# A change to a kernel

A Trainium2 kernel in raw Bass. Each change is traced through the code before it is run; then its result is given, and at the end why.

## The inputs

The reference program's inputs, by name, type and shape:

~~~text
x: float32 [12500, 128]
src: int32 [412500]
dst: int32 [412500]
edge_attr_50: float32 [412500, 50]
edge_weight: float32 [412500]
L0_gnn_W1: float32 [128, 128]
L0_gnn_b1: float32 [128]
L0_gnn_W2: float32 [128, 128]
L0_gnn_b2: float32 [128]
L1_gnn_lin1_w: float32 [128, 128]
L1_gnn_nn_w1: float32 [128, 50]
L1_gnn_nn_b1: float32 [128]
L1_gnn_nn_w2: float32 [128, 128]
L1_gnn_nn_b2: float32 [128]
L1_gnn_lin2_w: float32 [128, 128]
L1_gnn_lin2_b: float32 [128]
~~~

## The kernel

This version passes the check below. Parts that the changes do not touch are left out, as marked.

~~~python
from contextlib import ExitStack
import concourse.bass as bass
from concourse import mybir
D = 128
P = 128
# ... lines 6 to 16 stand in the diff
T = -(-E // TE)
EPAD = T * TE
NGRP = -(-T // P)
# ... lines 20 to 26 stand in the diff
CUTOFF = 10.0
PI = 3.141592653589793
LN2 = 0.6931471805599453
SURE = 40.0
def edge_network_kernel(nc, x_rows, x_cols, src_cols, dst_cols, w_cols, src_rows, dst_rows,
                        attr_cols, W1, b1, W2, b2, lin1T, nn1T, nn2T, nnb2, lin2T, lin2b, out):
    f32, i32, i16, bf16 = mybir.dt.float32, mybir.dt.int32, mybir.dt.int16, mybir.dt.bfloat16
    ALU = mybir.AluOpType
    ACT = mybir.ActivationFunctionType
    AX = mybir.AxisListType
    ds = bass.ds
    ctx = ExitStack()
    with ctx:
        def sb(name, shape, dt):
            return ctx.enter_context(nc.sbuf_tensor(name, shape, dt))
        def sem(name):
            return ctx.enter_context(nc.semaphore(name))
# ... lines 44 to 47 left out
        x1_d = nc.dram_tensor("x1_d", [NPAD, D], f32, kind="Internal").ap()
        h1_parts = nc.dram_tensor("h1_parts", [NPAD, 3 * D], bf16, kind="Internal").ap()
        spare = nc.dram_tensor("spare", [32, 16], f32, kind="Internal").ap()
        tabs = [nc.dram_tensor(f"sum_table{k}", [TROWS, D], f32, kind="Internal").ap()
# ... lines 52 to 60 left out
        ident = sb("ident", [P, P], f32)
# ... lines 62 to 65 left out
        eps = sb("eps", [P, 1], f32)
        half = sb("half", [P, 1], f32)
        ones3 = sb("ones3", [3, P], bf16)
        bias3 = {n: sb(f"bias3_{n}", [3, HE], bf16) for n in ("b2", "nnb2", "lin2b")}
        zero = sb("zero", [P, 512], f32)
        w_sb = {n: sb(f"w_{n}", [P, D], f32) for n in ("W1", "W2", "lin1T", "nn2T", "lin2T")}
        nn1 = sb("nn1", [GAUSS + 1, D], f32)
        b1c = sb("b1c", [P, 1], f32)
        bank = [ctx.enter_context(nc.psum_tensor(f"bank{i}", [P, 512], f32)) for i in range(8)]
        with ExitStack() as c0:
            def sb0(name, shape, dt):
                return c0.enter_context(nc.sbuf_tensor(name, shape, dt))
# ... lines 78 to 92 left out
            with nc.Block() as block:
                @block.sync
                def _(sp):
# ... lines 96 to 121 left out
                def _(act):
                    act.dma_start(cols_i[:, 0, :], src_cols).then_inc(s_cols, 16)
                    act.dma_start(cols_i[:, 1, :], dst_cols).then_inc(s_cols, 16)
                    act.dma_start(wgt[:, :], w_cols).then_inc(s_cols, 16)
                    for i, v in enumerate((b2, nnb2, lin2b)):
                        act.dma_start(brow[0:1, i, :], v).then_inc(s_brow, 16)
                    act.wait_ge(s_cols, 48)
                    nc.scalar.activation(srcf[:, :], cols_i[:, 0, :], ACT.Copy).then_inc(s_fin, 1)
                    nc.scalar.activation(dstf[:, :], cols_i[:, 1, :], ACT.Copy).then_inc(s_fin, 1)
                @block.gpsimd
                def _(pool):
# ... lines 133 to 152 left out
                def _(dve):
# ... lines 154 to 159 left out
                    at = 2 * NGRP
# ... lines 161 to 174 left out
                    hi, mid, lo = (bpart[0:1, k, :, 0, :] for k in range(3))
# ... lines 176 to 190 left out
        with ExitStack() as c1:
            def sb1(name, shape, dt):
                return c1.enter_context(nc.sbuf_tensor(name, shape, dt))
            aggT = sb1("aggT", [D, NPAD], f32)
            with ExitStack() as c2:
                def sb2(name, shape, dt):
                    return c2.enter_context(nc.sbuf_tensor(name, shape, dt))
# ... lines 198 to 207 left out
                summed = sem("summed")
# ... lines 209 to 213 left out
                passed, scat_set, hot_set = sem("passed_pool"), sem("repeats_kept"), sem("hot_set")
                with nc.Block() as block:
                    @block.sync
                    def _(sp):
                        sp.dma_start(aggT[:, :], x_cols).then_inc(x_loaded, 16)
                        jobs = TileTable(sp, "sp0", nwin)
                        with sp.Fori(0, T) as t:
                            windows = jobs.windows()
                            with sp.Fori(0, windows):
                                j = jobs.number()
                                jobs.read_ahead(t)
                                for h in range(2):
                                    sp.wait_ge(dups_done, freed(j, h))
                                    sp.dma_start(srcb[h][:, :], src16[ds(t, 1), h * HE:(h + 1) * HE]
                                                 .broadcast_to([P, HE])).then_inc(srcb_ready[h], 16)
                                jobs.step()
                        sp.wait_ge(x_loaded, 16)
                    @block.scalar
                    def _(act):
# ... lines 233 to 253 left out
                    def _(pool):
# ... lines 255 to 273 left out
                    def _(pe):
# ... lines 275 to 293 left out
                    def _(dve):
# ... lines 295 to 300 left out
                        with dve.Fori(0, T) as t:
# ... lines 302 to 304 left out
                            with dve.Fori(0, windows):
# ... lines 306 to 322 left out
                                for s in range(SUB):
# ... lines 324 to 326 left out
                                    ins = dve.scalar_tensor_tensor(eq[s][:, :], srcb[h][:, o:o + P], srcf[:, ds(here + s, 1)], tri[:, :],
# ... lines 328 to 346 left out
            layer1_nodes(nc, sem, lambda n, s, d: c5.enter_context(nc.sbuf_tensor(n, s, d)), x1_d, tabs, w_sb["lin2T"],
                         bias3, ones3, ident, eps, zero, spare, bank, out)
def done(c, h):
    return 2 * c + h + CREDIT + 1
def freed(c, h):
    return 2 * c + h + CREDIT - 1
class TileTable:
    def __init__(self, engine, name, nwin, base=None):
        self.engine, self.nwin, self.base = engine, nwin, base
# ... lines 356 to 361 left out
    def windows(self):
        self.engine.reg_mov(self.count, self.next_count)
        if self.base is not None:
            self.engine.reg_mov(self.node, self.next_node)
        return self.engine.snap(self.count, min_val=1, max_val=-(-N // WIN))
    def number(self):
        return self.engine.snap(self.job, min_val=0, max_val=MAXJOBS)
    def first_node(self):
        return self.engine.snap(self.node, min_val=0, max_val=NPAD - WIN)
    def read_ahead(self, t):
        self.engine.reg_load(self.next_count, self.nwin[0:1, bass.ds(t + 1, 1)])
        if self.base is not None:
            self.engine.reg_load(self.next_node, self.base[0:1, bass.ds(t + 1, 1)])
    def step(self):
        self.engine.reg_add(self.job, self.job, 1)
        if self.base is not None:
            self.engine.reg_add(self.node, self.node, WIN)
def prime(engine, spare, semaphore, zero):
    engine.dma_start(spare, zero[0:1, 0:16]).then_inc(semaphore, 16)
# ... lines 381 to 531 stand in the diff
    turns = sbuf("turns", [P, T * SUB], f32)
    u = sbuf("u", [P, T * SUB], f32)
    half_pi = sbuf("half_pi", [P, 1], f32)
    steps, sined = sem("c_steps"), sem("c_sined")
    magic = 1.5 * 2.0 ** 23
    with nc.Block() as block:
        @block.vector
        def _(dve):
            dve.memset(half_pi[:, :], PI / 2).then_inc(steps, 1)
            dve.tensor_scalar(turns[:, :], wgt[:, :], 1.0 / (2 * CUTOFF), magic, ALU.mult, ALU.add).then_inc(steps, 1)
            dve.wait_ge(steps, 2)
            dve.tensor_scalar(turns[:, :], turns[:, :], magic, -2 * CUTOFF, ALU.subtract, ALU.mult).then_inc(steps, 1)
            dve.wait_ge(steps, 3)
            dve.tensor_tensor(u[:, :], wgt[:, :], turns[:, :], ALU.add).then_inc(steps, 1)
            dve.wait_ge(steps, 4)
            dve.scalar_tensor_tensor(u[:, :], u[:, :], -1.0, u[:, :], ALU.mult, ALU.max).then_inc(steps, 1)
            dve.wait_ge(steps, 5)
            dve.tensor_scalar(turns[:, :], srcf[:, :], spare_row[:, 0:1], -1.0, ALU.subtract, ALU.mult).then_inc(steps, 1)
            dve.wait_ge(steps, 6)
            dve.scalar_tensor_tensor(turns[:, :], repeats[:, :], 1.0, turns[:, :], ALU.min, ALU.mult).then_inc(steps, 1)
            dve.wait_ge(steps, 7)
            dve.tensor_tensor(scat[:, :], turns[:, :], srcf[:, :], ALU.add)
            dve.wait_ge(sined, 1)
            dve.tensor_tensor(wgt[:, :], u[:, :], u[:, :], ALU.mult)
        @block.scalar
        def _(act):
            act.wait_ge(steps, 5)
            nc.scalar.activation(u[:, :], u[:, :], ACT.Sin, bias=half_pi[:, 0:1], scale=-PI / (2 * CUTOFF)).then_inc(sined, 1)
def layer1_edges(nc, sem, sbuf, src16, dst16, attr_cols, h1_parts, tabs, srcf, wgt, scat, basef, base, nwin,
                 pidx, spare_row, half, ones3, zero, spare, bias3, nn1, nn2T, bank):
    f32, i32, i16, bf16 = mybir.dt.float32, mybir.dt.int32, mybir.dt.int16, mybir.dt.bfloat16
    ALU, ACT, ds = mybir.AluOpType, mybir.ActivationFunctionType, bass.ds
# ... lines 564 to 569 left out
    hid = [sbuf(f"hid{h}", [P, HE], f32) for h in range(2)]
    filt = [sbuf(f"filt{h}", [P, HE], f32) for h in range(2)]
    ohT = [sbuf(f"ohT{h}", [P, HE], bf16) for h in range(2)]
    same = [sbuf(f"same{s}", [P, P], f32) for s in range(SUB)]
    rows = [sbuf(f"rows{h}", [P, HE], f32) for h in range(2)]
    sidx_next = [sbuf(f"sidx_next{h}", [P, HALF], i32) for h in range(2)]
    sidx = [sbuf(f"sidx{h}", [P, HALF], i32) for h in range(2)]
    rel0 = sbuf("rel0", [P, 1], f32)
    attr_in, dstb_in, srcb_in, h1w_in = ([sem(f"{n}_in{h}") for h in range(2)] for n in ("attr", "dstb", "srcb", "h1w"))
    z1_set, z2_set, taken = sem("z1_set"), sem("z2_set"), sem("taken_set")
    exp1, ln1 = sem("exp1"), sem("ln1")
    exp2, ln2 = sem("exp2"), sem("ln2")
    oh_set, same_set, hid_set = sem("oh_set"), sem("same_set"), sem("hid_set")
    filt_set, msg_set = sem("filt_set"), sem("msg_set")
# ... lines 584 to 590 stand in the diff
        def _(sp):
            jobs = TileTable(sp, "sp1", nwin, base)
            with sp.Fori(0, T) as t:
                windows = jobs.windows()
                with sp.Fori(0, windows):
                    j = jobs.number()
                    node = jobs.first_node()
                    for h in range(2):
                        wait_apart(sp, z1_set, freed(j, h), passed_sp)
                        sp.dma_start(attr[h][:, :], attr_cols[:, ds(t * TE + h * HE, HE)]).then_inc(attr_in[h], 16)
                        wait_apart(sp, oh_set, freed(j, h), passed_sp)
                        sp.dma_start(dstb[h][:, :], dst16[ds(t, 1), h * HE:(h + 1) * HE].broadcast_to([P, HE])).then_inc(dstb_in[h], 16)
                        wait_apart(sp, same_set, freed(j, h), passed_sp)
                        sp.dma_start(srcb[h][:, :], src16[ds(t, 1), h * HE:(h + 1) * HE].broadcast_to([P, HE])).then_inc(srcb_in[h], 16)
                        wait_apart(sp, taken, freed(j, h), passed_sp)
                        sp.dma_start(h1w[h][0:WIN, :], h1_parts[ds(node, WIN), 0:2 * D]).then_inc(h1w_in[h], 16)
                        sp.dma_start(h1w[h][WIN:P, 0:D], h1_parts[ds(node, WIN), 2 * D:3 * D]).then_inc(h1w_in[h], 16)
                    jobs.read_ahead(t)
                    jobs.step()
        @block.tensor
        def _(pe):
# ... lines 612 to 615 left out
            def take_h1(j, h):
                pe.wait_ge(oh_set, done(j, h))
                pe.wait_ge(h1w_in[h], 32 * (j + 1))
                pe.wait_ge(msg_set, freed(j, h))
                for s in range(HALF):
                    nc.tensor.matmul(bank[4 + h][:, s * P:s * P + P], ohT[h][:, s * P:s * P + P],
                                     h1w[h][:, 0:D], start=True, stop=False)
                    ins = nc.tensor.matmul(bank[4 + h][:, s * P:s * P + P], ohT[h][0:WIN, s * P:s * P + P],
                                           h1w[h][0:WIN, D:2 * D], start=False, stop=True)
                ins.then_inc(taken, 1)
            def second_layer(j, h):
# ... lines 627 to 629 left out
                for s in range(HALF):
                    ins = nc.tensor.matmul(bank[2 + h][:, s * P:s * P + P], hid[h][:, s * P:s * P + P], nn2T[:, :],
                                           start=False, stop=(s == HALF - 1))
                ins.then_inc(z2_set, 1)
            def merge_before(j, h):
                pe.wait_ge(msg_set, freed(j, h))
                pe.wait_ge(rows_set, freed(j - 1, h))
                for s in range(HALF):
                    ins = nc.tensor.matmul(bank[6 + h][:, s * P:s * P + P], same[h * HALF + s][:, :],
# ... lines 639 to 661 left out
            end = jobs.number()
            merge_before(end, 0)
            merge_before(end, 1)
        @block.scalar
        def _(act):
            def soften(j, h, z, buf, made, used, s_exp, s_ln):
                act.wait_ge(made, done(j, h))
                act.wait_ge(used, freed(j, h))
                nc.scalar.activation(buf[:, :], z[:, :], ACT.Exp).then_inc(s_exp, 1)
                act.wait_ge(s_exp, done(j, h))
                nc.scalar.activation(buf[:, :], buf[:, :], ACT.Ln, bias=half[:, 0:1]).then_inc(s_ln, 1)
            def soften1(j, h):
                soften(j, h, bank[h], soft1[h], z1_set, hid_set, exp1, ln1)
            def soften2(j, h):
# ... lines 676 to 682 stand in the diff
                nc.scalar.activation(rows[h][:, :], bank[6 + h][:, :], ACT.Copy).then_inc(rows_set, 1)
            def stash_rows(j, h, here):
                act.wait_ge(sidx_set, freed(j, h))
                nc.scalar.activation(sidx_next[h][:, :], scat[:, ds(here + h * HALF, HALF)], ACT.Copy).then_inc(stash_set, 1)
            nc.scalar.preload_act_table_set("natural_log_exp_and_others")
            for s in (exp1, ln1):
                act.sem_inc(s, CREDIT)
            for s in (exp2, ln2):
                act.sem_inc(s, CREDIT - 1)
            for s in (rows_set, sidx_set, stash_set):
                act.sem_inc(s, CREDIT - 2)
            for h in range(2):
                nc.scalar.activation(sidx_next[h][:, :], spare_row[:, 0:1].broadcast_to([P, HALF]), ACT.Copy).then_inc(stash_set, 1)
# ... lines 696 to 712 left out
            end = jobs.number()
            soften2(end - 1, 1)
            rows_before(end, 0)
            rows_before(end, 1)
        @block.gpsimd
        def _(pool):
# ... lines 719 to 734 stand in the diff
                with pool.Fori(0, windows):
                    j = jobs.number()
                    scatter_before(j, 0)
                    jobs.read_ahead(t)
                    scatter_before(j, 1)
                    jobs.step()
# ... lines 741 to 748 stand in the diff
                dve.wait_ge(dstb_in[h], 16 * (j + 1))
                dve.wait_ge(taken, freed(j, h))
                dve.tensor_single_scalar(ohT[h][:, :], dstb[h][:, :], rel0[:, 0:1], ALU.is_equal).then_inc(oh_set, 1)
            def equal_src(j, h, here):
                dve.wait_ge(srcb_in[h], 16 * (j + 1))
                dve.wait_ge(merged, freed(j, h))
                for s in range(HALF):
                    at = ds(here + h * HALF + s, 1)
                    ins = dve.tensor_scalar(same[h * HALF + s][:, :], srcb[h][:, s * P:s * P + P], srcf[:, at], wgt[:, at],
                                            ALU.is_equal, ALU.mult)
                ins.then_inc(same_set, 1)
            def hidden(j, h):
                dve.wait_ge(ln1, done(j, h))
                dve.wait_ge(z2_set, freed(j, h))
                dve.scalar_tensor_tensor(hid[h][:, :], soft1[h][:, :], SURE, bank[h][:, :], ALU.min, ALU.max).then_inc(hid_set, 1)
            def message(j, h, merges):
                dve.wait_ge(ln2, done(j, h))
# ... lines 766 to 779 left out
            with dve.Fori(0, T) as t:
# ... lines 781 to 784 left out
                dve.tensor_tensor(rel0[:, :], pidx[:, :], basef[:, ds(t, 1)], ALU.add).then_inc(rel_set, 1)
                with dve.Fori(0, windows):
# ... lines 787 to 791 left out
                    message(j - 1, 1, freed(j - 1, 1))
# ... lines 793 to 795 left out
                    dve.wait_ge(oh_set, done(j, 1))
                    dve.tensor_single_scalar(rel0[:, :], rel0[:, :], float(WIN), ALU.add).then_inc(rel_set, 1)
                    equal_src(j, 1, here)
                    message(j, 0, freed(j, 0))
                    jobs.step()
# ... lines 801 to 891 stand in the diff
    import numpy as np
    import concourse.bacc as bacc
    from concourse.bass_utils import run_bass_kernel_spmd
    x, src, dst, attr, w = (np.asarray(a) for a in (x, src, dst, edge_attr_50, edge_weight))
    pad = EPAD - E
    src = np.concatenate([src, np.arange(N, N + pad, dtype=src.dtype)])
    dst = np.concatenate([dst, np.full(pad, N - 1, dst.dtype)])
    w = np.concatenate([w, np.zeros(pad, w.dtype)])
    xp = np.zeros((NPAD, D), x.dtype)
    xp[:N] = x
    at = np.zeros((1 + GAUSS, EPAD), attr.dtype)
    at[0] = 1
    at[1:, :E] = attr.T
    def cols(a):
        return np.ascontiguousarray(a.reshape(T * SUB, P).T)
    row = lambda a: np.asarray(a).reshape(1, D)
    tr = lambda a: np.ascontiguousarray(np.asarray(a).T)
    ins = {
# ... lines 910 to 922 left out
~~~

## The check

Each version is built for the chip and then run in the instruction-level simulator with its race detector on. The run must end, and the outputs must be finite and agree with the reference within bounds. A version can fail by a data race, a semaphore race, a deadlock, NaN or inf, wrong values, a read of memory that it has not written, or a refusal by the build. The simulator fills memory that was never written with NaN and refuses most reads of bytes that still belong to an earlier tile. The race detector takes semaphore waits and drains, with what follows from them, as order. Queue order serves between TensorE's matmuls and transposes, except in the row-tile case below; on another engine it does not order a compute instruction's write after an earlier compute instruction's read, whatever the distance. It also counts as data races, when nothing orders them, two engines on one PSUM bank and 32-partition quadrant, reads included; two matmuls from different row tiles of one tiling mode into one bank and quadrant; and two Pool instructions in which different Q7 cores both read or both write the same 16 partitions, the cores being counted from each operand's start partition. A wait on an engine's compute instruction covers its earlier compute instructions. Most reads of SBUF or PSUM bytes last written under another tensor's name are refused, padding included.

## Change 1, to the kernel above

~~~diff
--- before.py
+++ after.py
@@ -6,11 +6,12 @@
 N = 12500
 E = 412500
 GAUSS = 50
-CHUNK = 512
-NH = CHUNK // 2
-NPAD = -(-N // CHUNK) * CHUNK
+UNIT = 512
+G = UNIT // P
+UNITS = -(-N // UNIT)
+PAIRS = max(0, (UNITS - 2) // 2)
+NPAD = UNITS * UNIT
 SUB = 8
-NCH = NPAD // CHUNK
 HALF = SUB // 2
 HE = HALF * P
 TE = SUB * P
@@ -20,7 +21,7 @@
 WIN = 64
 SPARE = NPAD
 TROWS = NPAD + P
-NTAB = SUB
+NTAB = HALF
 MAXJOBS = T * (-(-N // WIN))
 LN_EPS = 1e-5
 CREDIT = 4
@@ -381,151 +382,171 @@
 def wait_apart(engine, semaphore, value, passed):
     engine.wait_ge(semaphore, value)
     engine.sem_inc(passed, 1)
-LN_STEPS = 16
-def layer_norm_stats(dve, steps, passed, at, y, stats, mean_var):
-    wait_apart(dve, steps, at + 1, passed)
-    for i in range(2):
-        dve.bn_stats(stats[:, i, :], y[:, i, :]).then_inc(steps, 1)
-    wait_apart(dve, steps, at + 3, passed)
-    for i in range(2):
-        dve.bn_aggr(mean_var[:, i, :], stats[:, i, :]).then_inc(steps, 1)
-def layer_norm_apply(dve, steps, passed, at, y, mean_var, std, rstd, rows):
-    ALU = mybir.AluOpType
+LN_STEPS = 2 + 3 * G
+def ln_step(c, h, k):
+    return LN_STEPS * (2 * c + h + 2) + k
+Y_SET, VAR_SET, LN_DONE = 1, 1 + 2 * G, LN_STEPS
+def layer_norm_stats(dve, steps, passed, c, h, y, stats, mean_var):
+    wait_apart(dve, steps, ln_step(c, h, Y_SET), passed)
+    for g in range(G):
+        dve.bn_stats(stats[:, g, :], y[:, g, :]).then_inc(steps, 1)
+    wait_apart(dve, steps, ln_step(c, h, 1 + G), passed)
+    for g in range(G):
+        dve.bn_aggr(mean_var[:, g, :], stats[:, g, :]).then_inc(steps, 1)
+def layer_norm_apply(dve, steps, passed, c, h, y, mean_var, std, rstd, rows):
     dve.reciprocal(rstd[:, :], std[:, :]).then_inc(steps, 1)
-    wait_apart(dve, steps, at + 1, passed)
-    for i in range(2):
-        dve.tensor_scalar(rows[:, i, :], y[:, i, :], mean_var[:, i, 0:1], rstd[:, i:i + 1],
-                          ALU.subtract, ALU.mult).then_inc(steps, 1)
+    wait_apart(dve, steps, ln_step(c, h, VAR_SET + 1), passed)
+    for g in range(G):
+        dve.tensor_scalar(rows[:, g, :], y[:, g, :], mean_var[:, g, 0:1], rstd[:, g:g + 1],
+                          mybir.AluOpType.subtract, mybir.AluOpType.mult).then_inc(steps, 1)
+def in_turn(engine, *stages):
+    for u in range(-2, 0):
+        for ahead, stage in stages:
+            if 0 <= u + ahead < UNITS:
+                stage(0, u + ahead)
+    with engine.Fori(0, PAIRS) as c:
+        for h in range(2):
+            for ahead, stage in stages:
+                stage(c, h + ahead)
+    for u in range(2 * PAIRS, UNITS):
+        for ahead, stage in stages:
+            if u + ahead < UNITS:
+                stage(PAIRS, u + ahead - 2 * PAIRS)
+def unit_nodes(c, h):
+    return bass.ds(c * 2 * UNIT + h * UNIT, UNIT)
+def unit_rows(dram, c, h):
+    return dram[unit_nodes(c, h), :].rearrange("(p g) d -> p g d", g=G)
 def layer0_nodes(nc, sem, sbuf, aggT, x_rows, x1_d, h1_parts, tab0, w_sb, b1c, bias3, ones3, ident, eps, zero, spare, bank):
     f32, bf16 = mybir.dt.float32, mybir.dt.bfloat16
-    ALU, ACT, ds = mybir.AluOpType, mybir.ActivationFunctionType, bass.ds
-    hidT = [sbuf(f"n_hidT{h}", [P, NH], f32) for h in range(2)]
-    xr = [sbuf(f"n_xr{h}", [P, 2, D], f32) for h in range(2)]
-    y = [sbuf(f"n_y{h}", [P, 2, D], f32) for h in range(2)]
-    x1 = [sbuf(f"n_x1{h}", [P, 2, D], f32) for h in range(2)]
-    x1T = [sbuf(f"n_x1T{h}", [P, NH], f32) for h in range(2)]
-    h1 = [sbuf(f"n_h1{h}", [P, 2, D], f32) for h in range(2)]
-    parts = [sbuf(f"n_parts{h}", [P, 2, 3, D], bf16) for h in range(2)]
-    rest = [sbuf(f"n_rest{h}", [P, 2, 2, D], f32) for h in range(2)]
-    stats = [sbuf(f"n_stats{h}", [P, 2, 6], f32) for h in range(2)]
-    mean_var = [sbuf(f"n_mv{h}", [P, 2, 2], f32) for h in range(2)]
-    std = [sbuf(f"n_std{h}", [P, 2], f32) for h in range(2)]
-    rstd = [sbuf(f"n_rstd{h}", [P, 2], f32) for h in range(2)]
-    var_set, std_set, passed = sem("n_var_set"), sem("n_std_set"), sem("n_passed")
-    up, hid, down, turned, turned_out, lin = (sem(f"n_{n}") for n in ("up", "hid", "down", "turned", "turned_out", "lin"))
-    x1_set, h1_set, parts_set, steps = sem("n_x1_set"), sem("n_h1_set"), sem("n_parts_set"), sem("n_steps")
-    split = sem("n_split")
-    xr_ready = [sem(f"n_xr_ready{h}") for h in range(2)]
-    x1_stored, h1_stored, parts_stored = ([sem(f"n_{n}_stored{h}") for h in range(2)] for n in ("x1", "h1", "parts"))
+    ALU, ACT = mybir.AluOpType, mybir.ActivationFunctionType
+    two = lambda name, shape, dt=f32: [sbuf(f"n_{name}{k}", shape, dt) for k in range(2)]
+    hidT, x1T = two("hidT", [P, G, P]), two("x1T", [P, UNIT])
+    xr, y, x1, h1, rest = (two(n, [P, G, D]) for n in ("xr", "y", "x1", "h1", "rest"))
+    parts = two("parts", [P, G, 3, D], bf16)
+    stats, mean_var = two("stats", [P, G, 6]), two("mv", [P, G, 2])
+    std, rstd = two("std", [P, G]), two("rstd", [P, G])
+    up, down, turned, lin = (sem(f"n_{n}") for n in ("up", "down", "turned", "lin"))
+    hid, std_set, x1T_set, h1_set, high_set, mid_set = (sem(f"n_{n}") for n in ("hid", "std", "x1T", "h1", "high", "mid"))
+    rest_set, parts_set, steps, passed = (sem(f"n_{n}") for n in ("rest", "parts", "steps", "passed"))
+    xr_in, x1_stored, h1_stored, parts_stored = ([sem(f"n_{n}{k}") for k in range(2)] for n in ("xr_in", "x1_st", "h1_st", "parts_st"))
+    def turns(c, h):
+        return c + h // 2
     with nc.Block() as block:
         @block.sync
         def _(sp):
-            for h in range(2):
-                for k, stored in enumerate((x1_stored, h1_stored, parts_stored)):
-                    prime(sp, spare[8 + 3 * h + k:9 + 3 * h + k, :], stored[h], zero)
-            with sp.Fori(0, NCH) as c:
-                for h in range(2):
-                    sp.wait_ge(x1_set, freed(c, h))
-                    sp.dma_start(xr[h][:, :, :], x_rows[ds(c * CHUNK + h * NH, NH), :].rearrange("(i p) d -> p i d", p=P)).then_inc(xr_ready[h], 16)
-                for h in range(2):
-                    sp.wait_ge(x1_set, done(c, h))
-                    sp.dma_start(x1_d[ds(c * CHUNK + h * NH, NH), :].rearrange("(i p) d -> p i d", p=P), x1[h][:, :, :]).then_inc(x1_stored[h], 16)
-                for h in range(2):
-                    sp.wait_ge(h1_set, done(c, h))
-                    sp.dma_start(tab0[ds(c * CHUNK + h * NH, NH), :].rearrange("(i p) d -> p i d", p=P), h1[h][:, :, :]).then_inc(h1_stored[h], 16)
-                    sp.wait_ge(parts_set, done(c, h))
-                    sp.dma_start(h1_parts[ds(c * CHUNK + h * NH, NH), :].rearrange("(i p) d -> p i d", p=P),
-                                 parts[h][:, :, :, :].rearrange("p i k d -> p i (k d)")).then_inc(parts_stored[h], 16)
-            for h in range(2):
-                sp.wait_ge(x1_stored[h], 16 * (NCH + 1))
-                sp.wait_ge(h1_stored[h], 16 * (NCH + 1))
-                sp.wait_ge(parts_stored[h], 16 * (NCH + 1))
+            def load(c, h):
+                k = h % 2
+                sp.wait_ge(steps, ln_step(c, h - 2, Y_SET))
+                sp.dma_start(xr[k][:, :, :], unit_rows(x_rows, c, h)).then_inc(xr_in[k], 16)
+            def store_x1(c, h):
+                k = h % 2
+                sp.wait_ge(steps, ln_step(c, h, LN_DONE))
+                sp.dma_start(unit_rows(x1_d, c, h), x1[k][:, :, :]).then_inc(x1_stored[k], 16)
+            def store_h1(c, h):
+                k = h % 2
+                sp.wait_ge(h1_set, done(c, h))
+                sp.dma_start(unit_rows(tab0, c, h), h1[k][:, :, :]).then_inc(h1_stored[k], 16)
+                sp.wait_ge(parts_set, done(c, h))
+                sp.dma_start(unit_rows(h1_parts, c, h), parts[k][:, :, :, :].rearrange("p g k d -> p g (k d)")).then_inc(parts_stored[k], 16)
+            for k in range(2):
+                for i, stored in enumerate((x1_stored, h1_stored, parts_stored)):
+                    prime(sp, spare[8 + 3 * k + i:9 + 3 * k + i, :], stored[k], zero)
+            in_turn(sp, (2, load), (1, store_x1), (0, store_h1))
+            for k in range(2):
+                for stored in (x1_stored, h1_stored, parts_stored):
+                    sp.wait_ge(stored[k], 16 * (1 + (UNITS + 1 - k) // 2))
         @block.tensor
         def _(pe):
+            def first(c, h):
+                k = h % 2
+                pe.wait_ge(hid, freed(c, h))
+                nc.tensor.matmul(bank[k][:, :], w_sb["W1"][:, :], aggT[:, unit_nodes(c, h)], start=True, stop=True).then_inc(up, 1)
+            def second(c, h):
+                k = h % 2
+                pe.wait_ge(steps, ln_step(c, h - 2, Y_SET))
+                nc.tensor.matmul(bank[2 + k][:, :], ones3[:, :], bias3["b2"][:, :], start=True, stop=False)
+                pe.wait_ge(hid, done(c, h))
+                for g in range(G):
+                    ins = nc.tensor.matmul(bank[2 + k][:, g * P:g * P + P], hidT[k][:, g, :], w_sb["W2"][:, :],
+                                           start=False, stop=(g == G - 1))
+                ins.then_inc(down, 1)
+            def turn(c, h):
+                k = h % 2
+                pe.wait_ge(steps, ln_step(c, h, LN_DONE))
+                pe.wait_ge(x1T_set, freed(c, h))
+                for g in range(G):
+                    ins = nc.tensor.transpose(bank[4 + k][:, g * P:g * P + P], x1[k][:, g, :], ident[:, :])
+                ins.then_inc(turned, 1)
+            def linear(c, h):
+                k = h % 2
+                pe.wait_ge(x1T_set, done(c, h))
+                pe.wait_ge(h1_set, freed(c, h))
+                for g in range(G):
+                    ins = nc.tensor.matmul(bank[6 + k][:, g * P:g * P + P], x1T[k][:, g * P:g * P + P], w_sb["lin1T"][:, :],
+                                           start=True, stop=True)
+                ins.then_inc(lin, 1)
             for s in (up, down, turned, lin):
                 pe.sem_inc(s, CREDIT)
-            with pe.Fori(0, NCH) as c:
-                for h in range(2):
-                    pe.wait_ge(hid, freed(c, h))
-                    nc.tensor.matmul(bank[h][:, 0:NH], w_sb["W1"][:, :], aggT[:, ds(c * CHUNK + h * NH, NH)],
-                                     start=True, stop=True).then_inc(up, 1)
-                for h in range(2):
-                    pe.wait_ge(hid, done(c, h))
-                    pe.wait_ge(x1_set, freed(c, h))
-                    nc.tensor.matmul(bank[2 + h][:, 0:NH], ones3[:, :], bias3["b2"][:, 0:NH], start=True, stop=False)
-                    for i in range(2):
-                        ins = nc.tensor.matmul(bank[2 + h][:, i * P:i * P + P], hidT[h][:, i * P:i * P + P], w_sb["W2"][:, :],
-                                               start=False, stop=(i == 1))
-                    ins.then_inc(down, 1)
-                for h in range(2):
-                    pe.wait_ge(x1_set, done(c, h))
-                    pe.wait_ge(turned_out, freed(c, h))
-                    for i in range(2):
-                        ins = nc.tensor.transpose(bank[4 + h][:, i * P:i * P + P], x1[h][:, i, :], ident[:, :])
-                    ins.then_inc(turned, 1)
-                for h in range(2):
-                    pe.wait_ge(turned_out, done(c, h))
-                    pe.wait_ge(h1_set, freed(c, h))
-                    for i in range(2):
-                        ins = nc.tensor.matmul(bank[6 + h][:, i * P:i * P + P], x1T[h][:, i * P:i * P + P], w_sb["lin1T"][:, :],
-                                               start=True, stop=True)
-                    ins.then_inc(lin, 1)
+            in_turn(pe, (2, first), (1, second), (0, turn), (0, linear))
         @block.scalar
         def _(act):
-            for s in (hid, turned_out, h1_set, std_set):
+            def relu(c, h):
+                k = h % 2
+                act.wait_ge(up, done(c, h))
+                act.wait_ge(down, freed(c, h))
+                nc.scalar.activation(hidT[k][:, :, :], bank[k][:, :].rearrange("f (p g) -> f g p", g=G), ACT.Relu,
+                                     bias=b1c[:, 0:1]).then_inc(hid, 1)
+            def root(c, h):
+                k = h % 2
+                act.wait_ge(steps, ln_step(c, h, VAR_SET))
+                nc.scalar.activation(std[k][:, :], mean_var[k][:, :, 1], ACT.Sqrt, bias=eps[:, 0:1]).then_inc(std_set, 1)
+            def take_x1T(c, h):
+                k = h % 2
+                act.wait_ge(turned, done(c, h))
+                act.wait_ge(lin, freed(c, h))
+                nc.scalar.activation(x1T[k][:, :], bank[4 + k][:, :], ACT.Copy).then_inc(x1T_set, 1)
+            def take_h1(c, h):
+                k = h % 2
+                act.wait_ge(lin, done(c, h))
+                act.wait_ge(h1_stored[k], 16 * (turns(c, h) + 1))
+                act.wait_ge(rest_set, freed(c, h))
+                nc.scalar.activation(h1[k][:, :, :], bank[6 + k][:, :].rearrange("p (g d) -> p g d", g=G),
+                                     ACT.Copy).then_inc(h1_set, 1)
+                act.wait_ge(parts_stored[k], 16 * (turns(c, h) + 1))
+                act.wait_ge(h1_set, done(c, h))
+                nc.scalar.activation(parts[k][:, :, 0, :], h1[k][:, :, :], ACT.Copy).then_inc(high_set, 1)
+                act.wait_ge(rest_set, done(c, h))
+                nc.scalar.activation(parts[k][:, :, 2, :], rest[k][:, :, :], ACT.Copy).then_inc(mid_set, 1)
+            for s in (hid, std_set, x1T_set, h1_set, high_set, mid_set):
                 act.sem_inc(s, CREDIT)
-            with act.Fori(0, NCH) as c:
-                for h in range(2):
-                    act.wait_ge(up, done(c, h))
-                    act.wait_ge(down, freed(c, h))
-                    nc.scalar.activation(hidT[h][:, :], bank[h][:, 0:NH], ACT.Relu, bias=b1c[:, 0:1]).then_inc(hid, 1)
-                for h in range(2):
-                    act.wait_ge(var_set, done(c, h))
-                    nc.scalar.activation(std[h][:, :], mean_var[h][:, :, 1], ACT.Sqrt, bias=eps[:, 0:1]).then_inc(std_set, 1)
-                for h in range(2):
-                    act.wait_ge(turned, done(c, h))
-                    act.wait_ge(lin, freed(c, h))
-                    nc.scalar.activation(x1T[h][:, :], bank[4 + h][:, 0:NH], ACT.Copy).then_inc(turned_out, 1)
-                for h in range(2):
-                    act.wait_ge(lin, done(c, h))
-                    act.wait_ge(h1_stored[h], 16 * (c + 1))
-                    act.wait_ge(parts_set, freed(c, h))
-                    nc.scalar.activation(h1[h][:, :, :], bank[6 + h][:, 0:NH].rearrange("p (i d) -> p i d", i=2),
-                                         ACT.Copy).then_inc(h1_set, 1)
+            in_turn(act, (2, relu), (0, take_x1T), (1, root), (0, take_h1))
         @block.vector
         def _(dve):
-            for s in (x1_set, parts_set, var_set):
+            def residual(c, h):
+                k = h % 2
+                dve.wait_ge(down, done(c, h))
+                dve.wait_ge(xr_in[k], 16 * (turns(c, h) + 1))
+                dve.tensor_tensor(y[k][:, :, :], bank[2 + k][:, :].rearrange("p (g d) -> p g d", g=G),
+                                  xr[k][:, :, :], ALU.add).then_inc(steps, 1)
+                layer_norm_stats(dve, steps, passed, c, h, y[k], stats[k], mean_var[k])
+            def norm(c, h):
+                k = h % 2
+                dve.wait_ge(std_set, done(c, h))
+                dve.wait_ge(x1_stored[k], 16 * (turns(c, h) + 1))
+                wait_apart(dve, turned, freed(c, h), passed)
+                layer_norm_apply(dve, steps, passed, c, h, y[k], mean_var[k], std[k], rstd[k], x1[k])
+            def split(c, h):
+                k = h % 2
+                dve.wait_ge(high_set, done(c, h))
+                dve.wait_ge(parts_set, freed(c, h))
+                dve.tensor_tensor(rest[k][:, :, :], h1[k][:, :, :], parts[k][:, :, 0, :], ALU.subtract).then_inc(rest_set, 1)
+                dve.wait_ge(mid_set, done(c, h))
+                dve.wait_ge(rest_set, done(c, h))
+                dve.tensor_tensor(parts[k][:, :, 1, :], rest[k][:, :, :], parts[k][:, :, 2, :], ALU.subtract).then_inc(parts_set, 1)
+            for s in (rest_set, parts_set):
                 dve.sem_inc(s, CREDIT)
-            with dve.Fori(0, NCH) as c:
-                for h in range(2):
-                    dve.wait_ge(down, done(c, h))
-                    dve.wait_ge(xr_ready[h], 16 * (c + 1))
-                    dve.wait_ge(x1_stored[h], 16 * (c + 1))
-                    dve.wait_ge(turned, freed(c, h))
-                    dve.tensor_tensor(y[h][:, :, :], bank[2 + h][:, 0:NH].rearrange("p (i d) -> p i d", i=2),
-                                      xr[h][:, :, :], ALU.add).then_inc(steps, 1)
-                    layer_norm_stats(dve, steps, passed, LN_STEPS * c + 5 * h, y[h], stats[h], mean_var[h])
-                    dve.wait_ge(steps, LN_STEPS * c + 5 * h + 5)
-                    dve.sem_inc(var_set, 1)
-                for h in range(2):
-                    dve.wait_ge(std_set, done(c, h))
-                    layer_norm_apply(dve, steps, passed, LN_STEPS * c + 10 + 3 * h, y[h], mean_var[h], std[h], rstd[h], x1[h])
-                    dve.wait_ge(steps, LN_STEPS * c + 13 + 3 * h)
-                    dve.sem_inc(x1_set, 1)
-                for h in range(2):
-                    b = h1[h][:, :, :]
-                    at = 8 * c + 4 * h
-                    dve.wait_ge(h1_set, done(c, h))
-                    dve.wait_ge(parts_stored[h], 16 * (c + 1))
-                    dve.tensor_copy(parts[h][:, :, 0, :], b).then_inc(split, 1)
-                    dve.wait_ge(split, at + 1)
-                    dve.tensor_tensor(rest[h][:, :, 0, :], b, parts[h][:, :, 0, :], ALU.subtract).then_inc(split, 1)
-                    dve.wait_ge(split, at + 2)
-                    dve.tensor_copy(parts[h][:, :, 2, :], rest[h][:, :, 0, :]).then_inc(split, 1)
-                    dve.wait_ge(split, at + 3)
-                    dve.tensor_tensor(parts[h][:, :, 1, :], rest[h][:, :, 0, :], parts[h][:, :, 2, :], ALU.subtract).then_inc(split, 1)
-                    dve.wait_ge(split, at + 4)
-                    dve.sem_inc(parts_set, 1)
+            dve.sem_inc(steps, 2 * LN_STEPS)
+            in_turn(dve, (1, residual), (1, norm), (0, split))
 def layer1_edge_tables(nc, sem, sbuf, wgt, srcf, repeats, spare_row, scat):
     ALU, ACT = mybir.AluOpType, mybir.ActivationFunctionType
     f32 = mybir.dt.float32
@@ -584,7 +605,7 @@
     merged = sem("merged")
     sidx_set, rows_set, stash_set = sem("sidx_set"), sem("rows_set"), sem("stash_set")
     rel_set, zeros_set, z2_zero = sem("rel1_set"), sem("zeros_set"), sem("z2_zero")
-    scattered = [sem(f"scattered{s}") for s in range(SUB)]
+    scattered = [sem(f"scattered{s}") for s in range(NTAB)]
     passed, passed_sp, passed_dve = sem("e_passed_pool"), sem("e_passed_sp"), sem("e_passed_dve")
     with nc.Block() as block:
         @block.sync
@@ -676,7 +697,7 @@
                 soften(j, h, bank[2 + h], soft2[h], z2_set, filt_set, exp2, ln2)
             def rows_before(j, h):
                 for s in range(HALF):
-                    act.wait_ge(scattered[h * HALF + s], 16 * (j + 1))
+                    act.wait_ge(scattered[s], 16 * (2 * j + h + 1))
                 act.wait_ge(stash_set, freed(j, h))
                 nc.scalar.activation(sidx[h][:, :], sidx_next[h][:, :], ACT.Copy).then_inc(sidx_set, 1)
                 act.wait_ge(merged, freed(j, h))
@@ -719,16 +740,15 @@
             def scatter_before(j, h):
                 pool.wait_ge(sidx_set, freed(j, h))
                 for s in range(HALF):
-                    g = h * HALF + s
-                    pool.wait_ge(scattered[g], 16 * (j + 1))
+                    pool.wait_ge(scattered[s], 16 * (2 * j + h + 2))
                     if s == 0:
                         wait_apart(pool, rows_set, freed(j, h), passed)
                     else:
                         pool.sem_inc(passed, 1)
-                    pool.indirect_dma_start(tabs[g], bass.IndirectOffsetOnAxis(ap=sidx[h][:, s:s + 1], axis=0),
-                                            rows[h][:, s * P:s * P + P], None, compute_op=ALU.add).then_inc(scattered[g], 16)
-            for g in range(SUB):
-                prime(pool, spare[16 + g:17 + g, :], scattered[g], zero)
+                    pool.indirect_dma_start(tabs[s], bass.IndirectOffsetOnAxis(ap=sidx[h][:, s:s + 1], axis=0),
+                                            rows[h][:, s * P:s * P + P], None, compute_op=ALU.add).then_inc(scattered[s], 16)
+            for k in range(2 * NTAB):
+                prime(pool, spare[16 + k:17 + k, :], scattered[k % NTAB], zero)
             jobs = TileTable(pool, "pool1", nwin)
             with pool.Fori(0, T) as t:
                 windows = jobs.windows()
@@ -741,8 +761,8 @@
             end = jobs.number()
             scatter_before(end, 0)
             scatter_before(end, 1)
-            for g in range(SUB):
-                pool.wait_ge(scattered[g], 16 * (end + 2))
+            for s in range(NTAB):
+                pool.wait_ge(scattered[s], 16 * (2 * end + 4))
         @block.vector
         def _(dve):
             def one_hot(j, h):
@@ -801,91 +821,100 @@
             message(jobs.number() - 1, 1, freed(jobs.number() - 1, 1))
 def layer1_nodes(nc, sem, sbuf, x1_d, tabs, lin2T, bias3, ones3, ident, eps, zero, spare, bank, out):
     f32 = mybir.dt.float32
-    ALU, ACT, ds = mybir.AluOpType, mybir.ActivationFunctionType, bass.ds
-    tab = [[sbuf(f"tab{h}_{k}", [P, 2, D], f32) for k in range(NTAB)] for h in range(2)]
-    h2T = [sbuf(f"f_h2T{h}", [P, NH], f32) for h in range(2)]
-    x1 = [sbuf(f"f_x1{h}", [P, 2, D], f32) for h in range(2)]
-    y = [sbuf(f"f_y{h}", [P, 2, D], f32) for h in range(2)]
-    o = [sbuf(f"f_o{h}", [P, 2, D], f32) for h in range(2)]
-    stats = [sbuf(f"f_stats{h}", [P, 2, 6], f32) for h in range(2)]
-    mean_var = [sbuf(f"f_mv{h}", [P, 2, 2], f32) for h in range(2)]
-    std = [sbuf(f"f_std{h}", [P, 2], f32) for h in range(2)]
-    rstd = [sbuf(f"f_rstd{h}", [P, 2], f32) for h in range(2)]
-    var_set, std_set, passed = sem("f_var_set"), sem("f_std_set"), sem("f_passed")
-    loaded = [sem(f"f_loaded{h}") for h in range(2)]
-    stored = [sem(f"f_stored{h}") for h in range(2)]
-    turned, turned_out, lin, steps, o_set = (sem(f"f_{n}") for n in ("turned", "turned_out", "lin", "steps", "o_set"))
-    nload = 16 * (NTAB + 1)
+    ALU, ACT = mybir.AluOpType, mybir.ActivationFunctionType
+    two = lambda name, shape: [sbuf(f"f_{name}{k}", shape, f32) for k in range(2)]
+    tab = two("tab", [P, NTAB, G, D])
+    h2T = two("h2T", [P, UNIT])
+    x1, y, o = (two(n, [P, G, D]) for n in ("x1", "y", "o"))
+    stats, mean_var = two("stats", [P, G, 6]), two("mv", [P, G, 2])
+    std, rstd = two("std", [P, G]), two("rstd", [P, G])
+    turned, lin = sem("f_turned"), sem("f_lin")
+    h2T_set, std_set = sem("f_h2T"), sem("f_std")
+    paired, summed, steps, passed = (sem(f"f_{n}") for n in ("paired", "summed", "steps", "passed"))
+    tab_in, x1_in, stored = ([sem(f"f_{n}{k}") for k in range(2)] for n in ("tab_in", "x1_in", "stored"))
     with nc.Block() as block:
         @block.sync
         def _(sp):
-            with sp.Fori(0, NCH) as c:
-                for h in range(2):
-                    at = ds(c * CHUNK + h * NH, NH)
-                    sp.wait_ge(turned, freed(c, h))
-                    sp.wait_ge(o_set, freed(c, h))
-                    for k in range(NTAB):
-                        sp.dma_start(tab[h][k][:, :, :], tabs[k][at, :].rearrange("(i p) d -> p i d", p=P)).then_inc(loaded[h], 16)
-                    sp.dma_start(x1[h][:, :, :], x1_d[at, :].rearrange("(i p) d -> p i d", p=P)).then_inc(loaded[h], 16)
+            def load_tables(c, h):
+                k = h % 2
+                sp.wait_ge(turned, freed(c, h))
+                for i in range(NTAB):
+                    sp.dma_start(tab[k][:, i, :, :], unit_rows(tabs[i], c, h)).then_inc(tab_in[k], 16)
+            def load_x1(c, h):
+                k = h % 2
+                sp.wait_ge(steps, ln_step(c, h - 2, Y_SET))
+                sp.dma_start(x1[k][:, :, :], unit_rows(x1_d, c, h)).then_inc(x1_in[k], 16)
+            in_turn(sp, (2, load_tables), (1, load_x1))
         @block.tensor
         def _(pe):
+            def turn(c, h):
+                k = h % 2
+                pe.wait_ge(summed, done(c, h))
+                pe.wait_ge(h2T_set, freed(c, h))
+                for g in range(G):
+                    ins = nc.tensor.transpose(bank[k][:, g * P:g * P + P], tab[k][:, 0, g, :], ident[:, :])
+                ins.then_inc(turned, 1)
+            def linear(c, h):
+                k = h % 2
+                pe.wait_ge(steps, ln_step(c, h - 2, Y_SET))
+                nc.tensor.matmul(bank[2 + k][:, :], ones3[:, :], bias3["lin2b"][:, :], start=True, stop=False)
+                pe.wait_ge(h2T_set, done(c, h))
+                for g in range(G):
+                    ins = nc.tensor.matmul(bank[2 + k][:, g * P:g * P + P], h2T[k][:, g * P:g * P + P], lin2T[:, :],
+                                           start=False, stop=(g == G - 1))
+                ins.then_inc(lin, 1)
             for s in (turned, lin):
                 pe.sem_inc(s, CREDIT)
-            with pe.Fori(0, NCH) as c:
-                for h in range(2):
-                    pe.wait_ge(loaded[h], nload * (c + 1))
-                    pe.wait_ge(turned_out, freed(c, h))
-                    for i in range(2):
-                        for k in range(NTAB):
-                            ins = nc.tensor.matmul(bank[h][:, i * P:i * P + P], tab[h][k][:, i, :], ident[:, :],
-                                                   start=(k == 0), stop=(k == NTAB - 1))
-                    ins.then_inc(turned, 1)
-                for h in range(2):
-                    pe.wait_ge(turned_out, done(c, h))
-                    pe.wait_ge(o_set, freed(c, h))
-                    nc.tensor.matmul(bank[2 + h][:, 0:NH], ones3[:, :], bias3["lin2b"][:, 0:NH], start=True, stop=False)
-                    for i in range(2):
-                        ins = nc.tensor.matmul(bank[2 + h][:, i * P:i * P + P], h2T[h][:, i * P:i * P + P], lin2T[:, :],
-                                               start=False, stop=(i == 1))
-                    ins.then_inc(lin, 1)
+            in_turn(pe, (2, turn), (1, linear))
         @block.scalar
         def _(act):
-            act.sem_inc(turned_out, CREDIT)
-            act.sem_inc(std_set, CREDIT)
-            for h in range(2):
-                prime(act, spare[24 + h:25 + h, :], stored[h], zero)
-            with act.Fori(0, NCH) as c:
-                for h in range(2):
-                    act.wait_ge(turned, done(c, h))
-                    act.wait_ge(lin, freed(c, h))
-                    nc.scalar.activation(h2T[h][:, :], bank[h][:, 0:NH], ACT.Copy).then_inc(turned_out, 1)
-                for h in range(2):
-                    act.wait_ge(var_set, done(c, h))
-                    nc.scalar.activation(std[h][:, :], mean_var[h][:, :, 1], ACT.Sqrt, bias=eps[:, 0:1]).then_inc(std_set, 1)
-                for h in range(2):
-                    act.wait_ge(o_set, done(c, h))
-                    act.dma_start(out[ds(c * CHUNK + h * NH, NH), :].rearrange("(i p) d -> p i d", p=P), o[h][:, :, :]).then_inc(stored[h], 16)
-            for h in range(2):
-                act.wait_ge(stored[h], 16 * (NCH + 1))
+            def take_h2T(c, h):
+                k = h % 2
+                act.wait_ge(turned, done(c, h))
+                act.wait_ge(lin, freed(c, h))
+                nc.scalar.activation(h2T[k][:, :], bank[k][:, :], ACT.Copy).then_inc(h2T_set, 1)
+            def root(c, h):
+                k = h % 2
+                act.wait_ge(steps, ln_step(c, h, VAR_SET))
+                nc.scalar.activation(std[k][:, :], mean_var[k][:, :, 1], ACT.Sqrt, bias=eps[:, 0:1]).then_inc(std_set, 1)
+            for s in (h2T_set, std_set):
+                act.sem_inc(s, CREDIT)
+            in_turn(act, (2, take_h2T), (0, root))
+        @block.gpsimd
+        def _(pool):
+            def store(c, h):
+                k = h % 2
+                pool.wait_ge(steps, ln_step(c, h, LN_DONE))
+                pool.dma_start(unit_rows(out, c, h), o[k][:, :, :]).then_inc(stored[k], 16)
+            for k in range(2):
+                prime(pool, spare[24 + k:25 + k, :], stored[k], zero)
+            in_turn(pool, (0, store))
+            for k in range(2):
+                pool.wait_ge(stored[k], 16 * (1 + (UNITS + 1 - k) // 2))
         @block.vector
         def _(dve):
-            dve.sem_inc(o_set, CREDIT)
-            dve.sem_inc(var_set, CREDIT)
-            with dve.Fori(0, NCH) as c:
-                for h in range(2):
-                    dve.wait_ge(lin, done(c, h))
-                    dve.wait_ge(loaded[h], nload * (c + 1))
-                    dve.wait_ge(stored[h], 16 * (c + 1))
-                    dve.tensor_tensor(y[h][:, :, :], bank[2 + h][:, 0:NH].rearrange("p (i d) -> p i d", i=2),
-                                      x1[h][:, :, :], ALU.add).then_inc(steps, 1)
-                    layer_norm_stats(dve, steps, passed, LN_STEPS * c + 5 * h, y[h], stats[h], mean_var[h])
-                    dve.wait_ge(steps, LN_STEPS * c + 5 * h + 5)
-                    dve.sem_inc(var_set, 1)
-                for h in range(2):
-                    dve.wait_ge(std_set, done(c, h))
-                    layer_norm_apply(dve, steps, passed, LN_STEPS * c + 10 + 3 * h, y[h], mean_var[h], std[h], rstd[h], o[h])
-                    dve.wait_ge(steps, LN_STEPS * c + 13 + 3 * h)
-                    dve.sem_inc(o_set, 1)
+            def add_tables(c, h):
+                k = h % 2
+                dve.wait_ge(tab_in[k], 16 * NTAB * (c + h // 2 + 1))
+                dve.tensor_tensor(tab[k][:, 0:2, :, :], tab[k][:, 0:2, :, :], tab[k][:, 2:4, :, :], ALU.add).then_inc(paired, 1)
+                dve.wait_ge(paired, done(c, h))
+                dve.tensor_tensor(tab[k][:, 0, :, :], tab[k][:, 0, :, :], tab[k][:, 1, :, :], ALU.add).then_inc(summed, 1)
+            def residual(c, h):
+                k = h % 2
+                dve.wait_ge(lin, done(c, h))
+                dve.wait_ge(x1_in[k], 16 * (c + h // 2 + 1))
+                dve.tensor_tensor(y[k][:, :, :], bank[2 + k][:, :].rearrange("p (g d) -> p g d", g=G),
+                                  x1[k][:, :, :], ALU.add).then_inc(steps, 1)
+                layer_norm_stats(dve, steps, passed, c, h, y[k], stats[k], mean_var[k])
+            def norm(c, h):
+                k = h % 2
+                dve.wait_ge(std_set, done(c, h))
+                wait_apart(dve, stored[k], 16 * (c + h // 2 + 1), passed)
+                layer_norm_apply(dve, steps, passed, c, h, y[k], mean_var[k], std[k], rstd[k], o[k])
+            for s in (paired, summed):
+                dve.sem_inc(s, CREDIT)
+            dve.sem_inc(steps, 2 * LN_STEPS)
+            in_turn(dve, (2, add_tables), (0, residual), (0, norm))
 _OUTS = [((NPAD, D), "float32")]
 def kernel(x, src, dst, edge_attr_50, edge_weight, L0_gnn_W1, L0_gnn_b1, L0_gnn_W2, L0_gnn_b2,
            L1_gnn_lin1_w, L1_gnn_nn_w1, L1_gnn_nn_b1, L1_gnn_nn_w2, L1_gnn_nn_b2, L1_gnn_lin2_w, L1_gnn_lin2_b):
~~~

### Trace

1. Hunks in order.
 - Constants: UNIT=512, G=4, UNITS=25, PAIRS=11, NPAD=12800; NTAB goes from 8 to 4.
 - Layer norm: `ln_step` numbering on `steps`, and the driver `in_turn`.
 - `layer0_nodes`: stages over banks 0..7, `[P, G, D]` buffers, the split shared between ScalarE and VectorE, new semaphores.
 - `scattered`: four semaphores; `rows_before` and `scatter_before` use new thresholds; eight primes go onto four semaphores; a new end wait.
 - `layer1_nodes`: table sums on VectorE, output stores on the Pool queue, banks 0..3.

2. Does `in_turn` visit each unit once? An ahead-2 stage gets units 0 and 1 in the prologue, 2..23 in the loop (c=10, h=1 gives 20+3), and 24 at u=22. An ahead-0 stage gets 0..21 in the loop, then 22, 23, 24 with c=11 and h=0, 1, 2. The last offset is 24*512, ending at 12800=NPAD. `turns(11,2)`=12=24//2. Coverage is exact.

3. Do the `steps` counts fit? One unit adds 1 (y) + 4 + 4 + 1 (reciprocal) + 4 = 14 = `LN_STEPS`. The credit is 28. Unit 0 then has Y_SET at 29, VAR_SET at 37, the reciprocal at 38 and LN_DONE at 42, which equal `ln_step(0,0,·)` for 1, 9, 10, 14. `load(0,0)` waits for 1, met by the credit. Unit 2's load waits for 29, after unit 0 has read `xr[0]`. Unit 24 ends at 378.

4. Can layer 0 deadlock? At turn u, TensorE does first(u+2), second(u+1), turn(u), linear(u). ScalarE does relu(u+2), take_x1T(u), root(u+1), take_h1(u). VectorE does residual(u+1), norm(u+1), split(u). norm(u+1) needs root(u+1), which stands before take_h1(u), so ScalarE's wait for `rest_set` does not block it. linear(u) needs take_x1T(u), which needs turn(u) and, for its bank, linear(u-2). turn(u) needs norm(u), made one turn earlier. Each chain leads back to an earlier stage, the first and last turns included.

5. Layer 0 buffer reuse. first(u+2) rewrites bank k after `hid` for u. second rewrites bank 2+k after Y_SET of u-2. Banks 4+k and 6+k wait for `x1T_set` and `h1_set` of u-2. `y[k]` is rewritten after VectorE's wait for the preceding unit's Y_SET, which covers unit u-2's last `tensor_scalar` reads. `x1[k]` waits for both its store and `turned`.

6. May `h1[k]` be overwritten while ScalarE's own high copy from u-2 still reads it? `act.wait_ge(rest_set, freed(c, h))` requires rest(u-2), which followed `high_set` of u-2. `rest[k]` is rewritten after `high_set` of u, which covers ScalarE's earlier mid copy. The three parts wait for `parts_stored`, whose store waited for `parts_set`. These accesses are ordered.

7. Values in layer 0. Column p*4+g of the bank goes to `hidT[k][:, g, p]`, so the product's row p, group g is node 4p+g. `unit_rows` uses `(p g)`, the same map, on every load and store. Parts order is still high, low, mid. The bias operand is now all 512 columns of `bias3["b2"]`; its fill is in omitted lines, but its declared width HE is 512. Each accumulation stays inside one 2 KiB bank, and one `start=True` matmul opens it, in keeping with the Trainium skill's PSUM page.

8. Scatter semaphores. Pool primes `scattered[k % NTAB]` for k=0..7: two DMAs, each +16, on every semaphore, with no wait between them. `scatter_before(0,0)` waits for 32, (0,1) for 48, (1,0) for 64. Each scatter thus waits for the preceding accumulate on that table. For job 100, half 1 the wait is 16*203, exactly the two primes plus 201 scatters. The end wait 16*(2*end+4) equals two primes plus 2*(end+1) scatters. Pool's counts fit.

9. Does ScalarE's threshold also fit? `rows_before(j, h)` waits for 16*(2j+h+1). For (1,0) that is 48, after scatter (0,0), the last user of `rows[0]` and `sidx[0]`. For (0,1) it is 32, both primes. For (0,0) it is 16. Two primes of 16 may then be in flight on `scattered[s]`, and either can meet the 16, as can a mixture of their engine increments. The removed code had one prime per semaphore, so its wait for 16 was the full total.

10. Does a line order the second prime after that wait, or the wait after both primes? Pool issues all eight with only `prime(...)` between them. Pool's first printed wait on `scattered` is for 32 and holds back only the scatter. ScalarE's initial increments do not come from Pool's primes. The Trainium skill's "DMA: Bandwidth & Descriptors" states that DMAs on one queue are not ordered in completion, and that two in flight on one semaphore can fill each other's count. No data depends on the first wait, since both primes only copy `zero` into separate rows of `spare`; yet which increments satisfy it is undetermined. That matches the checker's description of a semaphore race.

11. Are other waits alike? `tab_in` takes four DMAs but waits for multiples of 64, the full group, and the next group waits for `turned`. `h1w_in` waits for 32 per job, again the whole. `x1_stored`, `xr_in` and `stored` have one in flight when an intermediate value is awaited. Only `scattered` at 16 sits between two concurrent increments. Later scatters run singly per semaphore.

12. `layer1_nodes`. add_tables(u+2) comes before residual(u) on VectorE, so turn(u+2), take_h2T(u+2) and root(u) can all advance; norm(u) then gets `std_set`. linear(u+1) waits for Y_SET of u-1, already made. Table reloads wait for `turned` of u-2, which followed `summed`. The second sum waits for `paired`. Final store totals are 16*14 for k=0 (13 units plus prime) and 16*13 for k=1. The Pool store reads SBUF and writes DRAM, which is legal. `tab` takes 16 KiB for both slots, and growth elsewhere is small.

13. The node phases trace cleanly in counts, reuse and progress. The one exposed place is ScalarE's first wait for 16 on each `scattered[s]`, with two unordered primes behind it. Final values would be right if the checker treated the primes as ordered. The forecast is therefore a semaphore race at the start of the edge phase, with some room for a pass.

Verdict before the run: it fails with a semaphore race (chance of passing: 42 in 100).

### Result

The version failed with a semaphore race.

~~~text
SemaphoreRace: Activation (I-1629) waits for semaphore $189 scattered0 >= 16, which can be met by Pool (I-1735) (incremented it to 16) and also by Pool (I-1739) (incremented it to 32): on hardware the wait may pass after either.
~~~

## Trying a fix

Steps 9 and 10 found it: I-1629 is `rows_before(0, 0)` waiting on `scattered0` for 16; I-1735 and I-1739 are Pool's primes k=0 and k=4. The second prime needs ordering behind the first's completion; a Pool wait supplies it and leaves every threshold unchanged.

~~~diff
--- before.py
+++ after.py
@@ -749,4 +749,6 @@
                                             rows[h][:, s * P:s * P + P], None, compute_op=ALU.add).then_inc(scattered[s], 16)
             for k in range(2 * NTAB):
+                if k >= NTAB:
+                    pool.wait_ge(scattered[k - NTAB], 16)
                 prime(pool, spare[16 + k:17 + k, :], scattered[k % NTAB], zero)
             jobs = TileTable(pool, "pool1", nwin)
~~~

With the wait, the increment to 32 is ordered after the first prime's full 16, the only increments that ScalarE's wait counts, so it is safe though not ordered after that wait. Later scatters already follow Pool's waits for 32, 48 and so on. Totals stay the same and the wait needs nothing but the first prime, so no deadlock arises. The remaining risk is a fault in the edge end or `layer1_nodes` that this one hid. Chance of passing: 85 in 100.

The patched version passed the check.

The run confirms that ordering each second prime behind the first ends the race and that no second fault follows in the simulator; the patched version was not run on a chip. The patch cures the fault and gives up only part of the overlap between the two rounds of primes: prime k=4 waits for prime k=0 alone and may still overlap the primes k=1 to 3. One prime per semaphore, with every threshold on `scattered` 16 lower, would be another place to mend, untested here.

## Why change 1 failed

The rule that decides the case is a settled point of the checker: an increment that a wait did not count is safe when it is ordered after the wait, or after the increments that the wait counted. The second prime was ordered after neither. Before the change each of the eight semaphores had one prime, so its first 16 was the full total.

By the code, only the checker objects. The primes read `zero` and write separate `spare` rows. At job 0, half 0, no scatter has yet used `sidx[0]` or `rows[0]`, so the early wait protects nothing. Pool's own first scatter waits for 32, which is both primes in full. No chip run is shown.

The trace in hindsight. The forecast was right. Steps 9 and 10 decided it, and they hold. The recount agrees with step 8: 32 after both primes, 48 after scatter (0,0), 16*203 at job 100, half 1. `LN_STEPS` is 14, the final `steps` value 378, and the store totals 16*14 and 16*13. Step 7 rests on left-out lines for the fill of `bias3["b2"]`. Step 12 gave the size of `tab` but formed no space total. The patched version has the same buffers and final counts, so its pass settles the doubts on build space, progress and values for the simulator. The trace named no second fault, and the run showed none.

To carry over. When semaphores are merged and given extra priming DMAs, compare each threshold of every waiter, on every engine, with the increments that can be in flight when it is awaited. Where a threshold counts only some of them, the others must be ordered after the wait or after the increments that it counts; a wait between the primes is one way.
